# A change to a kernel

A Trainium2 kernel in raw Bass. Each change is traced through the code before it is run; then its result is given, and at the end why.

## The inputs

The reference program's inputs, by name, type and shape:

~~~text
x: float32 [32, 128, 512]
itok_B_0_7: int32 [32]
itok_B_0_8: int32 [32]
condB_tauraws: float32 [32]
cond_256: float32 [32, 128]
condB_bn2: float32 [32]
cond_1024: float32 [32, 512]
condB_zX: float32 [32]
condB_zY: float32 [32]
condB_zR: float32 [32]
L0_cond_weight: float32 [8, 512, 512]
L0_cond_bias: float32 [8, 512]
L1_cond_W1: float32 [10, 512, 128]
L1_cond_b1: float32 [10, 128]
L1_cond_W2: float32 [10, 128, 512]
L1_cond_b2: float32 [10, 512]
L1_cond_gamma: float32 [10, 512]
L1_cond_beta: float32 [10, 512]
L2_cond_tau_ctx: float32 []
L2_cond_Wg: float32 [512, 1024]
L2_cond_bg: float32 [512]
L2_cond_Wn1: float32 [128, 512]
L2_cond_bn1: float32 [128]
L2_cond_Wsoma: float32 [512, 512]
L2_cond_bsoma: float32 [512]
L2_cond_Wtemp: float32 [512, 512]
L2_cond_btemp: float32 [512]
L2_cond_Wout: float32 [512, 512]
L2_cond_gamma: float32 [512]
L2_cond_beta: float32 [512]
~~~

## The kernel

This version passes the check below. Parts that the changes do not touch are left out, as marked.

~~~python
import concourse.bass as bass
from concourse import mybir
from contextlib import ExitStack
def cond_resid_kernel(nc, x, subject, language, tau, wn2, bn2, blend, zx, zy, zr, l0_w, l0_b,
                      l1_w1, l1_b1, l1_w2, l1_b2, l1_gamma, l1_beta, tau_ctx, wg, bg, wn1, bn1,
                      wsoma, bsoma, wtemp, btemp, wout, l2_gamma, l2_beta, out):
    f32, f32r, bf16, i32 = mybir.dt.float32, mybir.dt.float32r, mybir.dt.bfloat16, mybir.dt.int32
    ALU, ACT, AX = mybir.AluOpType, mybir.ActivationFunctionType, mybir.AxisListType
    P = 128
    NB, T, C = x.shape
    NS = l0_w.shape[0]
    NL, _, H1 = l1_w1.shape
    D = tau.shape[0]
    HN = wn1.shape[0]
    CC = C // P
    Q = 8
    NK = T // Q
    KG = P // D
    NG = NK // KG
    QUAD = 32
# ... lines 21 to 24 left out
    with ExitStack() as ctx:
        def sb(name, shape, dt=f32):
            return ctx.enter_context(nc.sbuf_tensor(name, shape, dt))
        def sem(name):
            return ctx.enter_context(nc.semaphore(name))
# ... lines 30 to 42 stand in the diff
                            ("btemp", C), ("b1", H1), ("bn1", HN)):
            TB[name] = (at, width)
            at += width
        tables = sb("tables", [P, at], bf16)
        n_table = at
# ... lines 48 to 55 left out
        ident = sb("ident", [P, P])
        neigh = sb("neigh", [P, P])
        decay = sb("decay", [P, NK, D])
        spread = sb("spread", [P, KG, Q])
        blend_n = sb("blend_n", [P, C])
        vj = sb("vj", [P, Q, C], f32r)
# ... lines 62 to 65 left out
        zb = sb("zb", [P, 2, 4])
# ... lines 67 to 69 left out
        ids_sb = sb("ids_sb", [1, 2, NB], i32)
        n_work = 0
        plan = {}
# ... lines 73 to 97 stand in the diff
        st_c, mv_c, rs_c = sm[:, 16:22], sm[:, 24:26], sm[:, 28:31]
        prep = [n_table]
        def scratch(width, dt=f32):
            v = work[:, prep[0]:prep[0] + width]
# ... lines 102 to 108 stand in the diff
        idf = scratch(2 * NB).rearrange("p (z b) -> p z b", z=2)
        wn1_raw, wn2_raw, bl_raw = scratch(C), scratch(P), scratch(C)
        e_decay = scratch(NK * D, i32).rearrange("p (k d) -> p k d", k=NK)
        e_spread = scratch(Q * KG, i32).rearrange("p (k q) -> p k q", q=Q)
        e_spread_f = scratch(Q * KG).rearrange("p (k q) -> p k q", q=Q)
        e_j, e_p = scratch(Q, i32), scratch(1, i32)
        e_j_f, p_f, alpha_j, alpha_ctx = scratch(Q), scratch(1), scratch(Q), scratch(1)
# ... lines 116 to 124 stand in the diff
        B_XG, B_C, B_A1, B_MOD, B_WG, B_R0, B_A2, B_R1 = bank
        h1_ps, h1T_ps, mt_ps, mn_ps = (B_MOD[:, 0:HN], B_MOD[:, P:2 * P], B_MOD[:, 2 * P:3 * P],
# ... lines 127 to 129 left out
        ident_ready = sem("ident_ready")
        raw_loaded = [sem("raw_loaded_even"), sem("raw_loaded_odd")]
# ... lines 132 to 144 stand in the diff
        lna_ready = sem("lna_ready")
        expo_ready = sem("expo_ready")
        raw_decay = sem("raw_decay")
        blend_turned = sem("blend_turned")
        blend_soft = sem("blend_soft")
        blend_back = sem("blend_back")
# ... lines 151 to 162 stand in the diff
            ng1_ready xb_ready x2_ready x2T_turned ctx_ready x2hi_ready x2lo_ready ctxhi_ready ctxlo_ready
# ... lines 164 to 169 stand in the diff
        def transfers(b, par):
            return 8 * b + 16 - 8 * par
        def live(b):
            return not isinstance(b, int) or 0 <= b < NB
        def past(b, n):
            return not isinstance(b, int) or b >= n
# ... lines 176 to 185 left out
        NSLAB = NS + 5
        N_CONST = 11 + 3 * KG
        N_POOL = 6 + 4 + 3
# ... lines 189 to 200 stand in the diff
            with engine.Fori(2, NS - 1, 2) as k:
                slab(k, 0)
                slab(k + 1, 1)
        block = ctx.enter_context(nc.Block())
        @block.sync
# ... lines 206 to 275 stand in the diff
            with nc.allow_non_contiguous_dma(reason="small constant rows and columns"):
                def one(dst, src):
                    pool.dma_start(dst, src).then_inc(const_loaded, 16)
# ... lines 279 to 317 left out
            pool.wait_ge(pool_done, n_done)
            g_.affine_select(out=spread[:, :, :], in_=spread[:, :, :], compare_op=ALU.is_ge, fill=0.0, base=D - 1,
# ... lines 320 to 325 stand in the diff
            pool.wait_ge(consts_dve, 1)
            def add_terms(B, w):
                pool.wait_ge(S["p_ready"], NW * B + w + 1)
                at_ = 0
                for j in W_TILES[w]:
                    n = NK * (Q - j)
                    dst = pj[:, 0].rearrange("p (a t) -> p a t", a=CC)[:, :, NK * j:T]
# ... lines 333 to 391 left out
            steps(pool, step)
# ... lines 393 to 426 stand in the diff
            a_.activation(alpha_j, e_j_f, ACT.Exp, scale=lnat[:, D:D + 1]).then_inc(achain, 1)
# ... lines 428 to 433 stand in the diff
                if live(B):
# ... lines 435 to 438 left out
                if live(B):
                    act.wait_ge(S["h1_done"], B + 1)
                    if past(B, 1):
# ... lines 442 to 450 stand in the diff
                    if past(B, 1):
                        act.wait_ge(S["mod_done"], B)
                    a_.activation(h1T, h1T_ps, ACT.Copy).then_inc(S["h1T_ready"], 1)
# ... lines 454 to 458 left out
                if live(B):
# ... lines 460 to 467 left out
                    a_.activation(g, B_WG[:, :], ACT.Tanh, scale=0.5).then_inc(S["tg_ready"], 1)
                if live(Cr):
# ... lines 470 to 476 stand in the diff
                        act.wait_ge(S["p_ready"], NW * B)
                    a_.activation(gT.rearrange("p (a q k) -> p a q k", a=CC, q=Q),
                                  B_XG[:, :].rearrange("p (a k q) -> p a q k", a=CC, q=Q), ACT.Copy).then_inc(S["gT_ready"], 1)
# ... lines 480 to 521 left out
                if live(Cr):
                    act.wait_ge(S["x3_ready"], Cr + 1)
                    if past(Cr, 1):
                        act.wait_ge(S["fin_ready"], Cr)
                    a_.activation(sq, x3, ACT.Square).then_inc(S["sq_ready"], 1)
            steps(act, step)
# ... lines 528 to 557 stand in the diff
                dve.wait_ge(dchain, done[0])
            for r in range(KG):
                link(v_.memset(lo_rows[r * D:(r + 1) * D, :], float(r % 2)))
            dve.wait_ge(rows_loaded, 27 * 16)
# ... lines 562 to 582 stand in the diff
            v_.tensor_scalar(subj_hot[:, :], idf[:, 0], p_f, None, ALU.is_equal).then_inc(hot_ready, 1)
# ... lines 584 to 586 left out
            link(v_.scalar_tensor_tensor(zt[:, :, 0], zraw[:, 1], -2.0, zt[:, :, 0], ALU.mult, ALU.add))
            link(v_.tensor_copy(zt[:, :, 1], zraw[:, 1]))
# ... lines 589 to 594 stand in the diff
            v_.tensor_tensor(bl_t, bl_ps, bl_m.unsqueeze(2).to_broadcast([P, CC, D]), ALU.subtract).then_inc(blend_shift, 1)
            dve.wait_ge(blend_exp, 1)
            link(v_.tensor_reduce(out=bl_m, in_=bl_t, op=ALU.add, axis=AX.X))
            link(v_.reciprocal(bl_m, bl_m))
# ... lines 599 to 613 stand in the diff
                v_.bn_stats(st, src).then_inc(S[f"st{n}_ready"], 1)
# ... lines 615 to 642 left out
            def step(i, par):
                A, B, Cr = i + 2, i + 1, i
                if live(Cr):
                    dve.wait_ge(S["tn_turned"], Cr + 1)
                    dve.wait_ge(S["acc_ready"], (Q - 1) * (Cr + 1))
                    if past(Cr, 1):
                        dve.wait_ge(S["gate_done"], Cr)
# ... lines 650 to 655 stand in the diff
                if live(B):
                    dve.wait_ge(S["mt_ready"], B + 1)
                    v_.tensor_scalar(m, mt, 0.25, 0.5, ALU.mult, ALU.add).then_inc(S["m_ready"], 1)
# ... lines 659 to 661 left out
                    v_.tensor_tensor(ms[:, :].rearrange("p (q k) -> p q k", q=Q), m.rearrange("p (k q) -> p q k", q=Q),
# ... lines 663 to 668 stand in the diff
                    dve.wait_ge(S["gT_ready"], B + 1)
                    for w in range(2):
# ... lines 671 to 680 stand in the diff
                if live(Cr):
                    dve.wait_ge(S["out_done"], Cr + 1)
# ... lines 683 to 727 left out
                if live(Cr):
                    dve.wait_ge(S["lap_done"], Cr + 1)
                    dve.wait_ge(S["nb_ready"], Cr + 1)
                    dve.wait_ge(S["nbe_ready"], Cr + 1)
# ... lines 732 to 740 stand in the diff
            mm = nc.tensor.matmul
            def turn(dst, src, n=CC):
                for a in range(n):
                    ins = nc.tensor.transpose(dst[:, a * P:(a + 1) * P], src[:, a * P:(a + 1) * P], ident[:, :])
                return ins
            def whole(dst, lhs, rhs, blocks=range(CC), start=False):
# ... lines 747 to 791 stand in the diff
                if w == 1 and past(B, 1):
                    pe.wait_ge(S["u_ready"], NG * B)
# ... lines 794 to 805 left out
            def state(B, s_):
# ... lines 807 to 812 left out
                mm(state_bank[s_][:, :], amat[:, s_ * KG:(s_ + 1) * KG, :].rearrange("p k d -> p (k d)"), g,
                   start=True, stop=True).then_inc(S["state_done"], 1)
# ... lines 815 to 821 stand in the diff
                pe.wait_ge(S["u_ready"], NG * (B + 1))
                for s_ in range(NG):
                    ins = mm(B_WG[s_ * QUAD:(s_ + 1) * QUAD, :], spread[:, :, :].rearrange("p k q -> p (k q)"), u[:, s_],
                             start=True, stop=True, tile_position=(0, s_ * QUAD))
                    ins.then_inc(S["spread_done"], 1)
            def step(i, par):
                A, B, Cr = i + 2, i + 1, i
                if live(B):
                    pe.wait_ge(S["x2hi_ready"], B + 1)
# ... lines 831 to 837 stand in the diff
                        pe.wait_ge(S["lap_ready"], Cr)
# ... lines 839 to 866 stand in the diff
                if live(B):
                    pe.wait_ge(S["m_ready"], B + 1)
# ... lines 869 to 920 stand in the diff
# ... lines 921 to 964 left out
~~~

## The check

Each version is built for the chip and then run in the instruction-level simulator with its race detector on. The run must end, and the outputs must be finite and agree with the reference within bounds. A version can fail by a data race, a semaphore race, a deadlock, NaN or inf, wrong values, a read of memory that it has not written, or a refusal by the build. The simulator fills memory that was never written with NaN and refuses most reads of bytes that still belong to an earlier tile. The race detector takes semaphore waits and drains, with what follows from them, as order. Queue order serves between TensorE's matmuls and transposes, except in the row-tile case below; on another engine it does not order a compute instruction's write after an earlier compute instruction's read, whatever the distance. It also counts as data races, when nothing orders them, two engines on one PSUM bank and 32-partition quadrant, reads included; two matmuls from different row tiles of one tiling mode into one bank and quadrant; and two Pool instructions in which different Q7 cores both read or both write the same 16 partitions, the cores being counted from each operand's start partition. A wait on an engine's compute instruction covers its earlier compute instructions. Most reads of SBUF or PSUM bytes last written under another tensor's name are refused, padding included.

## Change 1, to the kernel above

~~~diff
--- before.py
+++ after.py
@@ -30,13 +30,14 @@
         wg_r = sb("wg_r", [P, 2, 2 * CC, C], f32r)
         wsoma_r = sb("wsoma_r", [P, 2, CC, C], f32r)
         wn1_r = sb("wn1_r", [P, 2, CC, HN], f32r)
-        wtemp_t = sb("wtemp_t", [P, CC, C])
-        wout_t = sb("wout_t", [P, CC, C])
+        wtemp_r = sb("wtemp_r", [P, 2, CC, C], f32r)
+        wout_r = sb("wout_r", [P, 2, CC, C], f32r)
         wn2_t = sb("wn2_t", [P, P])
-        w0_t = sb("w0_t", [P, 2, CC, C])
-        w1_t = sb("w1_t", [P, 2, CC, H1])
-        w2_t = sb("w2_t", [P, 2, C])
+        w0_t = sb("w0_t", [P, CC, C])
+        w1_t = sb("w1_t", [P, CC, H1])
+        w2_t = sb("w2_t", [P, C])
         l0_wt_dram = nc.dram_tensor("l0_wt_dram", (NS, P, CC * C), f32, kind="Internal").ap()
+        PART_ROW = (0, 2 * QUAD, 3 * QUAD)
         TB = {}
         at = 0
         for name, width in (("b0", C), ("b2", C), ("gamma", C), ("beta", C), ("bg", C), ("bsoma", C),
@@ -73,25 +74,25 @@
         for name, width in (("actT", C), ("x1", C), ("h", H1), ("hT", H1), ("y", C),
                             ("n1", C), ("xb", C), ("x2", C), ("ctxT", C), ("g", C), ("gT", C), ("h1", HN),
                             ("h1T", HN), ("mt", T), ("m", T), ("amat", C), ("pj", 3 * C),
-                            ("u", NG * C), ("tempT", C), ("tn", C), ("soma", C), ("sg", C), ("sgT", C),
-                            ("x3", C), ("x2b", 2 * C), ("sq", C), ("nb", C), ("fin", 2 * C),
-                            ("mix", P), ("mixt", P), ("mixi", P), ("small", 64), ("x", 2 * C)):
+                            ("u", NG * C), ("tempT", C), ("tn", C), ("soma", C),
+                            ("x3", C), ("x2b", 2 * C), ("sq", C), ("nb", C), ("fin", C),
+                            ("mix", P), ("mixt", P), ("mixi", P), ("small", 64), ("x", C)):
             plan[name] = (n_work, width)
             n_work += width
         work = sb("work", [P, n_work])
         def buf(name):
             o, w = plan[name]
             return work[:, o:o + w]
-        x_sb = buf("x").rearrange("p (a c) -> p a c", a=2)
+        x_sb, fin = buf("x"), buf("fin")
         actT, x1, h, hT, y, n1, xb, x2 = (buf(n) for n in ("actT", "x1", "h", "hT", "y", "n1", "xb", "x2"))
         ctxT, g, gT, h1, h1T, mt, m = (buf(n) for n in ("ctxT", "g", "gT", "h1", "h1T", "mt", "m"))
         amat = buf("amat").rearrange("p (k d) -> p k d", d=D)
         pj = buf("pj").rearrange("p (w c) -> p w c", w=3)
         u = buf("u").rearrange("p (a c) -> p a c", a=NG)
-        tempT, tn, soma, sg, sgT, x3 = (buf(n) for n in ("tempT", "tn", "soma", "sg", "sgT", "x3"))
+        tempT, tn, soma, x3 = (buf(n) for n in ("tempT", "tn", "soma", "x3"))
+        sg = tempT
         x2b = buf("x2b").rearrange("p (a c) -> p a c", a=2)
         sq, nb = buf("sq"), buf("nb")
-        fin = buf("fin").rearrange("p (a c) -> p a c", a=2)
         mix, mixt, mixi = buf("mix"), buf("mixt"), buf("mixi")
         sm = buf("small")
         st_a, mv_a, rs_a = sm[:, 0:6], sm[:, 8:10], sm[:, 12:15]
@@ -102,7 +103,9 @@
             prep[0] += width
             assert prep[0] <= plan["x"][0]
             return v.bitcast(dt) if dt is not f32 else v
-        wt_buf = scratch(CC * C).rearrange("p (a c) -> p a c", a=CC)
+        wt_buf = scratch(2 * CC * C).rearrange("p (b a c) -> p b a c", b=2, a=CC)
+        vtmp = wt_buf.rearrange("p b a c -> p (b a) c")
+        raw_slab = [scratch(CC * C).rearrange("p (a c) -> p a c", a=CC), w0_t[:, :, :]]
         lnat, lnat2 = scratch(D + 2), scratch(D + 2)
         zraw = scratch(3 * NB).rearrange("p (z b) -> p z b", z=3)
         idr = scratch(2 * NB, i32).rearrange("p (z b) -> p z b", z=2)
@@ -116,9 +119,10 @@
         bl_m = scratch(CC)
         bl_t = scratch(CC * D).rearrange("p (a d) -> p a d", a=CC)
         bl_rep = scratch(CC * KG * D).rearrange("p (a r d) -> p a r d", a=CC, r=KG)
-        vtmp = scratch(C)
         x2h = sb("x2h", [P, 2, C], f32r)
         ctxh = sb("ctxh", [P, 2, C], f32r)
+        temph = sb("temph", [P, 2, C], f32r)
+        sgh = ctxh
         ms = sb("ms", [P, T], f32r)
         msh = sb("msh", [P, T], f32r)
         bank = [ctx.enter_context(nc.psum_tensor(f"bank{i}", [P, C], f32)) for i in range(8)]
@@ -132,13 +136,12 @@
         slab_turned = sem("slab_turned")
         act_evac = sem("act_evac")
         dve_evac = sem("dve_evac")
-        wt_stored = sem("wt_stored")
+        wt_stored = [sem("wt_stored_even"), sem("wt_stored_odd")]
         const_loaded = sem("const_loaded")
         ids_loaded = sem("ids_loaded")
         rows_zeroed = sem("rows_zeroed")
         rows_loaded = sem("rows_loaded")
         iota_ready = sem("iota_ready")
-        iota2_ready = sem("iota2_ready")
         pool_done = sem("pool_done")
         dchain = sem("dve_step_done")
         achain = sem("act_step_done")
@@ -151,12 +154,14 @@
         blend_shift = sem("blend_shift")
         blend_exp = sem("blend_exp")
         wn_turned = sem("wn_turned")
-        wn_hi = sem("wn_hi")
+        blend_copied = sem("blend_copied")
+        vj_full = sem("vj_full")
+        vj_hi = sem("vj_hi")
+        vj_lo = sem("vj_lo")
         consts_dve = sem("consts_dve")
         hot_ready = sem("hot_ready")
         zt_ready = sem("zt_ready")
-        S = {n: [sem(n + "_even"), sem(n + "_odd")] for n in ("x_loaded", "w0_loaded", "w1_loaded", "w2_loaded",
-                                                              "out_stored")}
+        S = {n: sem(n) for n in ("x_loaded", "w0_loaded", "w1_loaded", "w2_loaded", "out_stored")}
         names = """subj_set lang_set zb_set mix_set
             xT_turned xT_ready l0_done x1_ready x1T_turned x1T_ready h_done h_ready hT_turned hT_ready
             l1_done y_ready st1_ready mv1_ready ve1_ready rs1_ready nm1_ready n1_ready gamma_done beta_done
@@ -164,6 +169,7 @@
             h1_done h1_ready h1T_turned h1T_ready mod_done mt_ready m_ready msh_ready ms_ready mn_turned
             amat_ready wg_done tg_ready g_ready gT_turned gT_ready w_done p_ready acc_ready soma_done
             soma_ready state_done u_ready spread_done tn_ready tn_turned temp_ready x2b_ready gate_done gate_ready sg_ready
+            temphi_ready templo_ready sgTlo_ready
             sgT_turned sgT_ready out_done st2_ready mv2_ready ve2_ready rs2_ready nm2_ready n2_ready
             ng2_ready x3_ready sq_ready nb_ready nbe_ready lap_done lap_ready fin_ready""".split()
         S.update({n: sem(n) for n in names})
@@ -189,12 +195,10 @@
         ACC_AT = {j: n for n, j in enumerate(j for js in W_TILES for j in js if j)}
         def slab_bank(par, a):
             return bank[4 * par + a][:, :]
-        def evacuated(k):
-            half = CC // 2
-            if not isinstance(k, int) or k < NS:
-                return half * (k + 1)
-            m_ = k - NS + 1
-            return half * NS + CC * min(m_, 3) + half * max(m_ - 3, 0)
+        def act_copies(k):
+            return CC * (k + 1) + (0 if not isinstance(k, int) or k < NS else 2)
+        def dve_copies(k):
+            return CC * (k + 1 - NS) + 1
         def slabs(engine, slab):
             slab(0, 0)
             slab(1, 1)
@@ -206,70 +210,60 @@
         def _(sp):
             with nc.allow_non_contiguous_dma(reason="small constant rows and columns"):
                 def load_slab(k, par, src):
-                    if not isinstance(k, int) or k >= 2:
+                    if past(k, 2):
                         sp.wait_ge(slab_turned, (k - 1) * CC)
-                    sp.dma_start(w0_t[:, par], src.rearrange("(a p) c -> p a c", p=P)).then_inc(raw_loaded[par], 16)
+                    sp.dma_start(raw_slab[par], src.rearrange("(a p) c -> p a c", p=P)).then_inc(raw_loaded[par], 16)
+                def store_slab(k, par):
+                    sp.wait_ge(act_evac, act_copies(k))
+                    sp.dma_start(l0_wt_dram[bass.ds(k, 1)].rearrange("a p c -> (a p) c"),
+                                 wt_buf[:, par].rearrange("p a c -> p (a c)")).then_inc(wt_stored[par], 16)
+                load_slab(0, 0, l0_w[0])
+                load_slab(1, 1, l0_w[1])
                 sp.dma_start(ids_sb[0:1, 0, :], subject.rearrange("(a b) -> a b", a=1)).then_inc(ids_loaded, 16)
                 sp.dma_start(ids_sb[0:1, 1, :], language.rearrange("(a b) -> a b", a=1)).then_inc(ids_loaded, 16)
-                load_slab(0, 0, l0_w[0])
-                load_slab(1, 1, l0_w[1])
-                sp.wait_ge(rows_zeroed, 1)
-                stage = work[:, 0:n_table]
-                for part in range(3):
-                    r = QUAD * part
-                    for name, src, n in (("b0", l0_b, NS), ("b1", l1_b1, NL), ("b2", l1_b2, NL),
-                                         ("gamma", l1_gamma, NL), ("beta", l1_beta, NL)):
-                        o, w = TB[name]
-                        sp.dma_start(stage[r:r + n, o:o + w], src).then_inc(rows_loaded, 16)
-                    for name, src in (("bg", bg), ("bsoma", bsoma), ("btemp", btemp), ("bn1", bn1)):
-                        o, w = TB[name]
-                        sp.dma_start(stage[r:r + 1, o:o + w], src.rearrange("(a c) -> a c", a=1)).then_inc(rows_loaded, 16)
-                def store_slab(k):
-                    sp.wait_ge(act_evac, evacuated(k))
-                    sp.wait_ge(dve_evac, evacuated(k))
-                    sp.dma_start(l0_wt_dram[bass.ds(k, 1)].rearrange("a p c -> (a p) c"),
-                                 wt_buf.rearrange("p a c -> p (a c)")).then_inc(wt_stored, 16)
                 with sp.Fori(2, NS - 1, 2) as k:
                     for par in range(2):
                         load_slab(k + par, par, l0_w[bass.ds(k + par, 1)].rearrange("a o c -> (a o) c"))
-                        store_slab(k - 2 + par)
+                        store_slab(k - 2 + par, par)
                 for m_, src in enumerate(slab_sources()):
                     load_slab(NS + m_, (NS + m_) % 2, src)
                     if m_ < 2:
-                        store_slab(NS - 2 + m_)
+                        store_slab(NS - 2 + m_, m_)
                 sp.wait_ge(ids_loaded, 2 * 16)
-                sp.wait_ge(wt_stored, 16 * NS)
-                sp.wait_ge(slab_turned, NSLAB * CC)
-                def load_row(b, par):
-                    if past(b, 2):
-                        sp.wait_ge(S["l0_done"], b - 1)
-                        sp.wait_ge(S["h_done"], b - 1)
-                        sp.wait_ge(S["l1_done"], b - 1)
-                        sp.wait_ge(S["x1_ready"], b - 1)
-                    sp.dma_start(x_sb[:, par], x[bass.ds(b, 1)].rearrange("a t c -> (a t) c")).then_inc(S["x_loaded"][par], 16)
+                for par in range(2):
+                    sp.wait_ge(wt_stored[par], 8 * NS)
+                sp.wait_ge(slab_turned, (NSLAB - 1) * CC)
+                def load_row(b):
                     s_id = sp.value_load(ids_sb[0:1, 0, bass.ds(b, 1)], min_val=0, max_val=NS - 1)
                     l_id = sp.value_load(ids_sb[0:1, 1, bass.ds(b, 1)], min_val=0, max_val=NL - 1)
-                    sp.dma_start(w0_t[:, par].rearrange("p a c -> p (a c)"),
-                                 l0_wt_dram[bass.ds(s_id, 1)].rearrange("a p c -> (a p) c")).then_inc(S["w0_loaded"][par], 16)
-                    sp.dma_start(w1_t[:, par], l1_w1[bass.ds(l_id, 1)].rearrange("l (a p) h -> p (l a) h", p=P)).then_inc(S["w1_loaded"][par], 16)
-                    sp.dma_start(w2_t[:, par], l1_w2[bass.ds(l_id, 1)].rearrange("l h c -> (l h) c")).then_inc(S["w2_loaded"][par], 16)
-                def store_row(b, par):
+                    if past(b, 1):
+                        sp.wait_ge(S["l0_done"], b)
+                    sp.dma_start(w0_t[:, :, :].rearrange("p a c -> p (a c)"),
+                                 l0_wt_dram[bass.ds(s_id, 1)].rearrange("a p c -> (a p) c")).then_inc(S["w0_loaded"], 16)
+                    if past(b, 1):
+                        sp.wait_ge(S["x1_ready"], b)
+                    sp.dma_start(x_sb, x[bass.ds(b, 1)].rearrange("a t c -> (a t) c")).then_inc(S["x_loaded"], 16)
+                    if past(b, 1):
+                        sp.wait_ge(S["h_done"], b)
+                    sp.dma_start(w1_t[:, :, :], l1_w1[bass.ds(l_id, 1)].rearrange("l (a p) h -> p (l a) h", p=P)).then_inc(S["w1_loaded"], 16)
+                    if past(b, 1):
+                        sp.wait_ge(S["l1_done"], b)
+                    sp.dma_start(w2_t[:, :], l1_w2[bass.ds(l_id, 1)].rearrange("l h c -> (l h) c")).then_inc(S["w2_loaded"], 16)
+                def store_row(b):
                     sp.wait_ge(S["fin_ready"], b + 1)
-                    sp.dma_start(out[bass.ds(b, 1)].rearrange("a t c -> (a t) c"), fin[:, par]).then_inc(S["out_stored"][par], 16)
+                    sp.dma_start(out[bass.ds(b, 1)].rearrange("a t c -> (a t) c"), fin).then_inc(S["out_stored"], 16)
                 def step(i, par):
                     if live(i + 2):
-                        load_row(i + 2, par)
+                        load_row(i + 2)
                     if live(i - 1):
-                        store_row(i - 1, 1 - par)
+                        store_row(i - 1)
                 steps(sp, step)
-                store_row(NB - 1, 1)
-                for par in range(2):
-                    sp.wait_ge(S["out_stored"][par], transfers(NB - 2 + par, par))
+                store_row(NB - 1)
+                sp.wait_ge(S["out_stored"], 16 * NB)
         @block.gpsimd
         def _(pool):
             g_ = nc.gpsimd
             g_.memset(ident[:, :], 0.0).then_inc(pool_done, 1)
-            g_.memset(work[:, 0:n_table], 0.0).then_inc(rows_zeroed, 1)
             pool.wait_ge(pool_done, 1)
             g_.affine_select(out=ident[:, :], in_=ident[:, :], compare_op=ALU.not_equal, fill=1.0, base=0,
                              pattern=[[-1, P]], channel_multiplier=1).then_inc(ident_ready, 1)
@@ -320,6 +314,10 @@
                              pattern=[[D, KG], [0, Q]], channel_multiplier=-1).then_inc(pool_done, 1)
             n_done += 1
             assert n_done == N_POOL
+            pool.wait_ge(pool_done, n_done)
+            for j in range(Q):
+                pool.wait_ge(vj_hi, j + 1)
+                g_.tensor_tensor(vj[P // 2:P, j], vtmp[P // 2:P, j], vj[P // 2:P, j].bitcast(f32), ALU.subtract).then_inc(vj_lo, 1)
             pool.wait_ge(hot_ready, 2)
             pool.wait_ge(zt_ready, 1)
             pool.wait_ge(pool_done, n_done)
@@ -393,34 +391,33 @@
         @block.scalar
         def _(act):
             a_ = nc.scalar
+            with nc.allow_non_contiguous_dma(reason="small constant rows"):
+                act.wait_ge(rows_zeroed, 1)
+                stage = work[:, 0:n_table]
+                for r in PART_ROW:
+                    for name, src, n in (("b0", l0_b, NS), ("b1", l1_b1, NL), ("b2", l1_b2, NL),
+                                         ("gamma", l1_gamma, NL), ("beta", l1_beta, NL)):
+                        o, w = TB[name]
+                        act.dma_start(stage[r:r + n, o:o + w], src).then_inc(rows_loaded, 16)
+                    for name, src in (("bg", bg), ("bsoma", bsoma), ("btemp", btemp), ("bn1", bn1)):
+                        o, w = TB[name]
+                        act.dma_start(stage[r:r + 1, o:o + w], src.rearrange("(a c) -> a c", a=1)).then_inc(rows_loaded, 16)
             def slab(k, par):
-                if past(k, 1):
-                    act.wait_ge(wt_stored, 16 * k)
-                for a in range(2):
-                    act.wait_ge(slab_turned, k * CC + a + 1)
-                    a_.activation(wt_buf[:, a], slab_bank(par, a), ACT.Copy).then_inc(act_evac, 1)
-            slabs(act, slab)
-            for s_ in range(5):
-                k = NS + s_
+                if past(k, 2):
+                    act.wait_ge(wt_stored[par], transfers(k - 2, par))
                 for a in range(CC):
                     act.wait_ge(slab_turned, k * CC + a + 1)
-                    src = slab_bank(k % 2, a)
-                    if s_ < 2:
-                        a_.activation(wg_r[:, 0, s_ * CC + a], src, ACT.Copy).then_inc(act_evac, 1)
-                    elif s_ == 2:
-                        a_.activation(wsoma_r[:, 0, a], src, ACT.Copy).then_inc(act_evac, 1)
-                    elif a < 2:
-                        dst, f = ((wtemp_t, 1.0), (wout_t, 0.5))[s_ - 3]
-                        a_.activation(dst[:, a], src, ACT.Copy, scale=f).then_inc(act_evac, 1)
-            act.wait_ge(wn_turned, 1)
-            a_.activation(wn1_r[:, 0].rearrange("p a h -> p (a h)"), bank[0][:, :], ACT.Copy).then_inc(wn_hi, 1)
-            a_.activation(wn2_t[:, :], bank[1][:, 0:P], ACT.Copy).then_inc(wn_hi, 1)
+                    a_.activation(wt_buf[:, par, a], slab_bank(par, a), ACT.Copy).then_inc(act_evac, 1)
+            slabs(act, slab)
             act.wait_ge(const_loaded, N_CONST * 16)
             a_.activation(lnat2, lnat, ACT.Abs).then_inc(achain, 1)
             act.wait_ge(achain, 1)
             a_.activation(lnat2, lnat2, ACT.Exp, scale=-1.0).then_inc(achain, 1)
             act.wait_ge(achain, 2)
             a_.activation(lnat2, lnat2, ACT.Ln, bias=1.0).then_inc(achain, 1)
+            act.wait_ge(wn_turned, 1)
+            a_.activation(wn1_r[:, 0].rearrange("p a h -> p (a h)"), bank[0][:, :], ACT.Copy).then_inc(act_evac, 1)
+            a_.activation(wn2_t[:, :], bank[1][:, 0:P], ACT.Copy).then_inc(act_evac, 1)
             act.wait_ge(expo_ready, 1)
             a_.activation(decay[:, :, :], decay[:, :, :], ACT.Exp).then_inc(raw_decay, 1)
             a_.activation(spread[:, :, :], e_spread_f, ACT.Exp, scale=lnat[:, D:D + 1]).then_inc(raw_decay, 1)
@@ -428,6 +425,15 @@
             a_.activation(alpha_ctx, lnat[:, D + 1:D + 2], ACT.Exp).then_inc(achain, 1)
             act.wait_ge(blend_shift, 1)
             a_.activation(bl_t, bl_t, ACT.Exp).then_inc(blend_exp, 1)
+            for s_, dst in enumerate((wg_r[:, 0, 0:CC], wg_r[:, 0, CC:2 * CC], wsoma_r[:, 0], wtemp_r[:, 0], wout_r[:, 0])):
+                k = NS + s_
+                for a in range(CC):
+                    act.wait_ge(slab_turned, k * CC + a + 1)
+                    a_.activation(dst[:, a], slab_bank((k + 1) % 2, a), ACT.Copy, scale=(0.5 if s_ == 4 else 1.0)).then_inc(act_evac, 1)
+                if s_ == 1:
+                    for j in range(Q):
+                        act.wait_ge(vj_full, j + 1)
+                        a_.activation(vj[:, j], vtmp[:, j], ACT.Copy).then_inc(vj_hi, 1)
             act.wait_ge(consts_dve, 1)
             def step(i, par):
                 A, B, Cr = i + 2, i + 1, i
@@ -442,9 +448,10 @@
                         act.wait_ge(S["h1T_turned"], B)
                     a_.activation(h1, h1_ps, ACT.Gelu).then_inc(S["h1_ready"], 1)
                 if live(Cr):
+                    act.wait_ge(S["temp_ready"], Cr + 1)
+                    a_.activation(temph[:, 0], tempT, ACT.Copy).then_inc(S["temphi_ready"], 1)
                     act.wait_ge(S["gate_done"], Cr + 1)
-                    if past(Cr, 1):
-                        act.wait_ge(S["sgT_turned"], Cr)
+                    act.wait_ge(S["templo_ready"], Cr + 1)
                     a_.activation(sg, B_C[:, :], ACT.Tanh, scale=0.5).then_inc(S["gate_ready"], 1)
                 if live(B):
                     act.wait_ge(S["h1T_turned"], B + 1)
@@ -470,7 +477,7 @@
                     act.wait_ge(S["sgT_turned"], Cr + 1)
                     if past(Cr, 1):
                         act.wait_ge(S["out_done"], Cr)
-                    a_.activation(sgT, B_C[:, :], ACT.Copy).then_inc(S["sgT_ready"], 1)
+                    a_.activation(sgh[:, 0], B_C[:, :], ACT.Copy).then_inc(S["sgT_ready"], 1)
                 if live(B):
                     act.wait_ge(S["gT_turned"], B + 1)
                     if past(B, 1):
@@ -528,30 +535,8 @@
         @block.vector
         def _(dve):
             v_ = nc.vector
-            def slab(k, par):
-                if past(k, 1):
-                    dve.wait_ge(wt_stored, 16 * k)
-                for a in (2, 3):
-                    dve.wait_ge(slab_turned, k * CC + a + 1)
-                    v_.tensor_copy(wt_buf[:, a], slab_bank(par, a)).then_inc(dve_evac, 1)
-            slabs(dve, slab)
-            for s_ in range(5):
-                k = NS + s_
-                for a in range(CC):
-                    src = slab_bank(k % 2, a)
-                    if s_ < 3:
-                        hi, lo = ((wg_r[:, 0, s_ * CC + a], wg_r[:, 1, s_ * CC + a]) if s_ < 2 else
-                                  (wsoma_r[:, 0, a], wsoma_r[:, 1, a]))
-                        dve.wait_ge(act_evac, 2 * NS + CC * s_ + a + 1)
-                        v_.tensor_tensor(lo, src, hi.bitcast(f32), ALU.subtract).then_inc(dve_evac, 1)
-                    elif a >= 2:
-                        dve.wait_ge(slab_turned, k * CC + a + 1)
-                        dst, f = ((wtemp_t, 1.0), (wout_t, 0.5))[s_ - 3]
-                        v_.tensor_scalar(dst[:, a], src, f, None, ALU.mult).then_inc(dve_evac, 1)
-            dve.wait_ge(wn_hi, 1)
-            v_.tensor_tensor(wn1_r[:, 1].rearrange("p a h -> p (a h)"), bank[0][:, :],
-                             wn1_r[:, 0].rearrange("p a h -> p (a h)").bitcast(f32), ALU.subtract).then_inc(dchain, 1)
-            done = [1]
+            v_.memset(work[:, 0:n_table], 0.0).then_inc(rows_zeroed, 1)
+            done = [0]
             def link(ins):
                 ins.then_inc(dchain, 1)
                 done[0] += 1
@@ -562,21 +547,11 @@
             stage = work[:, 0:n_table]
             link(v_.tensor_copy(tables[:, :], stage))
             for part in (1, 2):
-                rows = slice(QUAD * part, QUAD * (part + 1))
-                for _ in range(part):
-                    link(v_.tensor_tensor(stage[rows], stage[rows], tables[rows, :], ALU.subtract))
-                    link(v_.tensor_copy(tables[rows, :], stage[rows]))
+                rows = slice(PART_ROW[part], P)
+                link(v_.tensor_tensor(stage[rows], stage[rows], tables[rows, :], ALU.subtract))
+                link(v_.tensor_copy(tables[rows, :], stage[rows]))
             dve.wait_ge(const_loaded, N_CONST * 16)
-            dve.wait_ge(achain, 3)
             dve.wait_ge(iota_ready, 4)
-            link(v_.tensor_scalar(lnat, lnat, 0.0, None, ALU.max))
-            link(v_.tensor_tensor(lnat, lnat, lnat2, ALU.add))
-            link(v_.tensor_scalar(lnat, lnat, -1.0, None, ALU.mult))
-            link(v_.tensor_scalar(decay[:, :, :], e_decay, 0.0, None, ALU.max))
-            link(v_.tensor_tensor(decay[:, :, :], decay[:, :, :],
-                                  lnat[:, 0:D].unsqueeze(1).to_broadcast([P, NK, D]), ALU.mult))
-            link(v_.tensor_copy(e_spread_f, e_spread))
-            v_.tensor_copy(e_j_f, e_j).then_inc(expo_ready, 1)
             link(v_.tensor_copy(idf, idr))
             link(v_.tensor_scalar(e_p, e_p, QUAD - 1, None, ALU.bitwise_and))
             link(v_.tensor_copy(p_f, e_p))
@@ -589,6 +564,18 @@
             link(v_.tensor_copy(zt[:, :, 2], zraw[:, 0]))
             v_.tensor_scalar(zt[:, :, 3], zraw[:, 2], -1.0, None, ALU.mult).then_inc(zt_ready, 1)
             link(v_.tensor_scalar(bn2_c[:, :], bn2_c[:, :], 0.5, None, ALU.mult))
+            dve.wait_ge(achain, 3)
+            link(v_.tensor_scalar(lnat, lnat, 0.0, None, ALU.max))
+            link(v_.tensor_tensor(lnat, lnat, lnat2, ALU.add))
+            link(v_.tensor_scalar(lnat, lnat, -1.0, None, ALU.mult))
+            link(v_.tensor_scalar(decay[:, :, :], e_decay, 0.0, None, ALU.max))
+            link(v_.tensor_tensor(decay[:, :, :], decay[:, :, :],
+                                  lnat[:, 0:D].unsqueeze(1).to_broadcast([P, NK, D]), ALU.mult))
+            link(v_.tensor_copy(e_spread_f, e_spread))
+            v_.tensor_copy(e_j_f, e_j).then_inc(expo_ready, 1)
+            dve.wait_ge(act_evac, act_copies(NS - 1) + 1)
+            v_.tensor_tensor(wn1_r[:, 1].rearrange("p a h -> p (a h)"), bank[0][:, :],
+                             wn1_r[:, 0].rearrange("p a h -> p (a h)").bitcast(f32), ALU.subtract).then_inc(dve_evac, 1)
             dve.wait_ge(blend_turned, 1)
             bl_ps = bank[2][:, 0:CC * D].rearrange("p (a d) -> p a d", a=CC)
             link(v_.tensor_reduce(out=bl_m, in_=bl_ps, op=ALU.max, axis=AX.X))
@@ -599,15 +586,24 @@
             for r in range(KG):
                 v_.tensor_tensor(bl_rep[:, :, r], bl_t, bl_m.unsqueeze(2).to_broadcast([P, CC, D]), ALU.mult).then_inc(blend_soft, 1)
             dve.wait_ge(blend_back, 1)
-            link(v_.tensor_copy(blend_n[:, :], bank[3][:, :]))
+            v_.tensor_copy(blend_n[:, :], bank[3][:, :]).then_inc(blend_copied, 1)
             dve.wait_ge(achain, 5)
+            dve.wait_ge(blend_copied, 1)
+            for par in range(2):
+                dve.wait_ge(wt_stored[par], 8 * NS)
             for j in range(Q):
-                link(v_.tensor_scalar(vtmp, blend_n[:, :], alpha_j[:, j:j + 1], None, ALU.mult))
-                link(v_.tensor_copy(vj[:, j], vtmp))
-                link(v_.tensor_tensor(vj[P // 2:P, j], vtmp[P // 2:P], vj[P // 2:P, j].bitcast(f32), ALU.subtract))
+                v_.tensor_scalar(vtmp[:, j], blend_n[:, :], alpha_j[:, j:j + 1], None, ALU.mult).then_inc(vj_full, 1)
+            for s_, w_ in enumerate((wg_r[:, :, 0:CC], wg_r[:, :, CC:2 * CC], wsoma_r, wtemp_r, wout_r)):
+                k = NS + s_
+                for a in range(CC):
+                    dve.wait_ge(act_evac, act_copies(k - 1) + (2 if s_ == 0 else 0) + a + 1)
+                    v_.scalar_tensor_tensor(w_[:, 1, a], slab_bank((k + 1) % 2, a), (0.5 if s_ == 4 else 1.0),
+                                            w_[:, 0, a].bitcast(f32), ALU.mult, ALU.subtract).then_inc(dve_evac, 1)
             link(v_.memset(ctx_decay[:, :, :], 1.0))
             link(v_.tensor_scalar(ctx_decay[:, :, :], ctx_decay[:, :, :], alpha_ctx, None, ALU.mult))
             dve.wait_ge(pool_done, N_POOL)
+            dve.wait_ge(vj_lo, Q)
+            dve.wait_ge(dve_evac, dve_copies(NSLAB - 1))
             v_.memset(ctx_decay[:, :, 0:1], 0.0).then_inc(consts_dve, 1)
             dve.wait_ge(consts_dve, 1)
             def stats(src, st, n, b):
@@ -650,6 +646,8 @@
                     v_.tensor_tensor(tempT.rearrange("p (a k q) -> p a k q", a=CC, q=Q),
                                      B_C[:, :].rearrange("p (a k q) -> p a k q", a=CC, q=Q),
                                      pj[:, 0].rearrange("p (a q k) -> p a k q", a=CC, q=Q), ALU.add).then_inc(S["temp_ready"], 1)
+                    dve.wait_ge(S["temphi_ready"], Cr + 1)
+                    v_.tensor_tensor(temph[:, 1], tempT, temph[:, 0].bitcast(f32), ALU.subtract).then_inc(S["templo_ready"], 1)
                     dve.wait_ge(S["gate_ready"], Cr + 1)
                     dve.wait_ge(S["soma_ready"], Cr + 1)
                     v_.scalar_tensor_tensor(sg, sg, 1.0, soma, ALU.add, ALU.mult).then_inc(S["sg_ready"], 1)
@@ -663,6 +661,10 @@
                                      msh[:, :].bitcast(f32).rearrange("p (k q) -> p q k", q=Q), ALU.subtract).then_inc(S["ms_ready"], 1)
                     dve.wait_ge(S["tg_ready"], B + 1)
                     v_.scalar_tensor_tensor(g, g, 1.0, x2, ALU.add, ALU.mult).then_inc(S["g_ready"], 1)
+                if live(Cr):
+                    dve.wait_ge(S["sgT_ready"], Cr + 1)
+                    v_.tensor_tensor(sgh[:, 1], B_C[:, :], sgh[:, 0].bitcast(f32), ALU.subtract).then_inc(S["sgTlo_ready"], 1)
+                if live(B):
                     dve.wait_ge(S["mn_turned"], B + 1)
                     v_.tensor_tensor(amat, decay[:, :, :], mn_ps[:, 0:D].unsqueeze(1).to_broadcast([P, NK, D]), ALU.mult).then_inc(S["amat_ready"], 1)
                 if live(B):
@@ -671,10 +673,10 @@
                         chunk_terms(B, w)
                 if live(A):
                     dve.wait_ge(S["l0_done"], A + 1)
-                    dve.wait_ge(S["x_loaded"][par], transfers(A, par))
+                    dve.wait_ge(S["x_loaded"], 16 * (A + 1))
                     if past(A, 1):
                         dve.wait_ge(S["xb_ready"], A)
-                    v_.tensor_tensor(x1, B_A2[:, :], x_sb[:, par], ALU.add).then_inc(S["x1_ready"], 1)
+                    v_.tensor_tensor(x1, B_A2[:, :], x_sb, ALU.add).then_inc(S["x1_ready"], 1)
                 if live(B):
                     for w in range(2, NW - 1):
                         chunk_terms(B, w)
@@ -732,9 +734,9 @@
                     v_.scalar_tensor_tensor(nb, nb, zb[:, par, 2:3], B_C[:, :], ALU.mult, ALU.add).then_inc(S["lap_ready"], 1)
                     dve.wait_ge(S["lap_ready"], Cr + 1)
                     dve.wait_ge(S["sq_ready"], Cr + 1)
-                    if past(Cr, 2):
-                        dve.wait_ge(S["out_stored"][par], transfers(Cr - 2, par))
-                    v_.scalar_tensor_tensor(fin[:, par], sq, zb[:, par, 3:4], nb, ALU.mult, ALU.add).then_inc(S["fin_ready"], 1)
+                    if past(Cr, 1):
+                        dve.wait_ge(S["out_stored"], 16 * Cr)
+                    v_.scalar_tensor_tensor(fin, sq, zb[:, par, 3:4], nb, ALU.mult, ALU.add).then_inc(S["fin_ready"], 1)
             steps(dve, step)
         @block.tensor
         def _(pe):
@@ -747,45 +749,55 @@
                 for a in blocks:
                     ins = mm(dst, lhs[:, a * P:(a + 1) * P], rhs[:, a], start=(start and a == 0), stop=(a == CC - 1))
                 return ins
-            def split_hi(dst, lhs, rhs, first=0, blocks=range(CC)):
+            def split_hi(dst, lhs, rhs, first=0, blocks=range(CC), start=False):
                 for a in blocks:
                     for part in range(2):
-                        mm(dst, lhs[:, 0, a * P:(a + 1) * P], rhs[:, part, first + a], start=False, stop=False)
+                        ins = mm(dst, lhs[0][:, a * P:(a + 1) * P], rhs[:, part, first + a],
+                                 start=(start and a + part == 0), stop=False)
+                return ins
             def split_lo(dst, lhs, rhs, first=0, blocks=range(CC), stop=False):
                 for a in blocks:
-                    ins = mm(dst, lhs[:, 1, a * P:(a + 1) * P], rhs[:, 0, first + a], start=False, stop=(stop and a == CC - 1))
+                    ins = mm(dst, lhs[1][:, a * P:(a + 1) * P], rhs[:, 0, first + a], start=False, stop=(stop and a == CC - 1))
                 return ins
             def split(dst, lhs, rhs, first=0, blocks=range(CC), stop=False):
                 split_hi(dst, lhs, rhs, first, blocks)
                 return split_lo(dst, lhs, rhs, first, blocks, stop)
+            sg_parts, temp_parts = (sgh[:, 0], sgh[:, 1]), (temph[:, 0], temph[:, 1])
+            x2_parts, ctx_parts = (x2h[:, 0], x2h[:, 1]), (ctxh[:, 0], ctxh[:, 1])
             pe.wait_ge(ident_ready, 1)
-            def slab(k, par):
+            def slab(k, par, banks):
                 pe.wait_ge(raw_loaded[par], transfers(k, par))
-                if past(k, 2):
-                    pe.wait_ge(act_evac, evacuated(k - 2))
-                    pe.wait_ge(dve_evac, evacuated(k - 2))
-                raw = w0_t[:, par]
                 for a in range(CC):
                     for o in range(CC):
-                        ins = nc.tensor.transpose(slab_bank(par, a)[:, o * P:(o + 1) * P], raw[:, o, a * P:(a + 1) * P], ident[:, :])
+                        ins = nc.tensor.transpose(slab_bank(banks, a)[:, o * P:(o + 1) * P],
+                                                  raw_slab[par][:, o, a * P:(a + 1) * P], ident[:, :])
                     ins.then_inc(slab_turned, 1)
-            slabs(pe, slab)
-            for k in range(NS, NSLAB):
-                slab(k, k % 2)
+            def l0_slab(k, par):
+                if past(k, 2):
+                    pe.wait_ge(act_evac, act_copies(k - 2))
+                slab(k, par, par)
+            slabs(pe, l0_slab)
             pe.wait_ge(const_loaded, N_CONST * 16)
-            pe.wait_ge(act_evac, evacuated(NSLAB - 1))
-            pe.wait_ge(dve_evac, evacuated(NSLAB - 1))
+            pe.wait_ge(act_evac, act_copies(NS - 2))
             turn(bank[0], wn1_raw)
             nc.tensor.transpose(bank[1][:, 0:P], wn2_raw, ident[:, :]).then_inc(wn_turned, 1)
             for a in range(CC):
                 ins = nc.tensor.transpose(bank[2][:, a * D:(a + 1) * D], bl_raw[0:D, a * P:(a + 1) * P], ident[0:D, 0:D])
             ins.then_inc(blend_turned, 1)
+            pe.wait_ge(act_evac, act_copies(NS - 1))
+            slab(NS, NS % 2, 1)
             pe.wait_ge(blend_soft, KG)
             for a in range(CC):
                 ins = nc.tensor.transpose(bank[3][:, a * P:(a + 1) * P], bl_rep[:, a].rearrange("p r d -> p (r d)"), ident[:, :])
             ins.then_inc(blend_back, 1)
+            pe.wait_ge(blend_copied, 1)
+            slab(NS + 1, (NS + 1) % 2, 0)
+            for k in range(NS + 2, NSLAB):
+                pe.wait_ge(act_evac, act_copies(k - 2))
+                pe.wait_ge(dve_evac, dve_copies(k - 2))
+                slab(k, k % 2, (k + 1) % 2)
+            pe.wait_ge(act_evac, act_copies(NSLAB - 1))
             pe.wait_ge(consts_dve, 1)
-            pe.wait_ge(wn_hi, 2)
             def chunk_weights(B, w):
                 if w == 0 and past(B, 1):
                     pe.wait_ge(S["u_ready"], NG * B - 2)
@@ -815,7 +827,7 @@
             def soma_part(B, blocks):
                 if blocks[0] == 0:
                     mm(B_MOD[:, :], ones[:, :], table("bsoma"), start=True, stop=False)
-                ins = split(B_MOD[:, :], x2h, wsoma_r, blocks=blocks, stop=True)
+                ins = split(B_MOD[:, :], x2_parts, wsoma_r, blocks=blocks, stop=True)
                 if blocks[-1] == CC - 1:
                     ins.then_inc(S["soma_done"], 1)
             def spread_states(B):
@@ -831,7 +843,7 @@
                     if past(B, 1):
                         pe.wait_ge(S["soma_ready"], B)
                     mm(h1_ps, ones[:, :], table("bn1"), start=True, stop=False)
-                    split_hi(h1_ps, x2h, wn1_r)
+                    split_hi(h1_ps, x2_parts, wn1_r)
                 if live(Cr):
                     pe.wait_ge(S["tn_ready"], Cr + 1)
                     if past(Cr, 1):
@@ -839,28 +851,30 @@
                     turn(B_C, tn).then_inc(S["tn_turned"], 1)
                 if live(B):
                     pe.wait_ge(S["x2lo_ready"], B + 1)
-                    split_lo(h1_ps, x2h, wn1_r, stop=True).then_inc(S["h1_done"], 1)
+                    split_lo(h1_ps, x2_parts, wn1_r, stop=True).then_inc(S["h1_done"], 1)
                     mm(B_WG[:, :], ones[:, :], table("bg"), start=True, stop=False)
-                    split(B_WG[:, :], x2h, wg_r)
-                if live(Cr):
-                    pe.wait_ge(S["temp_ready"], Cr + 1)
+                    split(B_WG[:, :], x2_parts, wg_r)
+                if live(Cr):
+                    pe.wait_ge(S["temphi_ready"], Cr + 1)
                     mm(B_C[:, :], ones[:, :], table("btemp"), start=True, stop=False)
-                    whole(B_C[:, :], tempT, wtemp_t).then_inc(S["gate_done"], 1)
+                    split_hi(B_C[:, :], temp_parts, wtemp_r)
+                    pe.wait_ge(S["templo_ready"], Cr + 1)
+                    split_lo(B_C[:, :], temp_parts, wtemp_r, stop=True).then_inc(S["gate_done"], 1)
                 if live(B):
                     pe.wait_ge(S["h1_ready"], B + 1)
                     nc.tensor.transpose(h1T_ps, h1, ident[:, :]).then_inc(S["h1T_turned"], 1)
                 if live(A):
-                    pe.wait_ge(S["x_loaded"][par], transfers(A, par))
+                    pe.wait_ge(S["x_loaded"], 16 * (A + 1))
                     if past(A, 1):
                         pe.wait_ge(S["ng1_ready"], A)
-                    turn(B_A1, x_sb[:, par]).then_inc(S["xT_turned"], 1)
+                    turn(B_A1, x_sb).then_inc(S["xT_turned"], 1)
                 if live(B):
                     pe.wait_ge(S["ctxhi_ready"], B + 1)
                     pe.wait_ge(S["ctxlo_ready"], B + 1)
-                    split(B_WG[:, :], ctxh, wg_r, CC, range(2))
+                    split(B_WG[:, :], ctx_parts, wg_r, CC, range(2))
                     pe.wait_ge(S["h1T_ready"], B + 1)
                     mm(mt_ps, wn2_t[:, :], h1T, start=True, stop=True).then_inc(S["mod_done"], 1)
-                    split(B_WG[:, :], ctxh, wg_r, CC, range(2, CC), stop=True).then_inc(S["wg_done"], 1)
+                    split(B_WG[:, :], ctx_parts, wg_r, CC, range(2, CC), stop=True).then_inc(S["wg_done"], 1)
                 if live(Cr):
                     pe.wait_ge(S["sg_ready"], Cr + 1)
                     turn(B_C, sg).then_inc(S["sgT_turned"], 1)
@@ -869,52 +883,52 @@
                     nc.tensor.transpose(mn_ps, m, ident[:, :]).then_inc(S["mn_turned"], 1)
                 if live(A):
                     pe.wait_ge(S["xT_ready"], A + 1)
-                    pe.wait_ge(S["w0_loaded"][par], transfers(A, par))
+                    pe.wait_ge(S["w0_loaded"], 16 * (A + 1))
                     pe.wait_ge(S["subj_set"], A + 1)
                     if past(A, 1):
                         pe.wait_ge(S["xb_ready"], A)
                     mm(B_A2[:, :], subj_rows[:, :], table("b0"), start=True, stop=False)
-                    whole(B_A2[:, :], actT, w0_t[:, par], (0,))
+                    whole(B_A2[:, :], actT, w0_t, (0,))
                 if live(B):
                     pe.wait_ge(S["g_ready"], B + 1)
                     turn(B_XG, g).then_inc(S["gT_turned"], 1)
                 for a in range(1, CC):
                     if live(A):
-                        ins = whole(B_A2[:, :], actT, w0_t[:, par], (a,))
+                        ins = whole(B_A2[:, :], actT, w0_t, (a,))
                         if a == CC - 1:
                             ins.then_inc(S["l0_done"], 1)
                     if live(B) and a > 1:
                         chunk_weights(B, a - 2)
                 if live(Cr):
-                    pe.wait_ge(S["sgT_ready"], Cr + 1)
-                    whole(B_C[:, :], sgT, wout_t, (0,), start=True)
+                    pe.wait_ge(S["sgTlo_ready"], Cr + 1)
+                    split_hi(B_C[:, :], sg_parts, wout_r, blocks=(0, 1), start=True)
                 if live(B):
                     chunk_weights(B, 2)
                 if live(A):
                     pe.wait_ge(S["x1_ready"], A + 1)
                     turn(B_A1, x1).then_inc(S["x1T_turned"], 1)
                 if live(Cr):
-                    whole(B_C[:, :], sgT, wout_t, (1,))
+                    split_hi(B_C[:, :], sg_parts, wout_r, blocks=(2, 3))
                 if live(B):
                     chunk_weights(B, 3)
                 if live(A):
                     pe.wait_ge(S["x1T_ready"], A + 1)
-                    pe.wait_ge(S["w1_loaded"][par], transfers(A, par))
+                    pe.wait_ge(S["w1_loaded"], 16 * (A + 1))
                     pe.wait_ge(S["lang_set"], A + 1)
                     mm(B_A1[:, 0:H1], lang_rows[:, :], table("b1"), start=True, stop=False)
-                    whole(B_A1[:, 0:H1], actT, w1_t[:, par]).then_inc(S["h_done"], 1)
-                if live(Cr):
-                    whole(B_C[:, :], sgT, wout_t, (2,))
+                    whole(B_A1[:, 0:H1], actT, w1_t).then_inc(S["h_done"], 1)
+                if live(Cr):
+                    split_lo(B_C[:, :], sg_parts, wout_r, blocks=(0, 1))
                 if live(A):
                     pe.wait_ge(S["h_ready"], A + 1)
                     nc.tensor.transpose(B_A1[:, H1:2 * H1], h, ident[:, :]).then_inc(S["hT_turned"], 1)
                 if live(Cr):
-                    whole(B_C[:, :], sgT, wout_t, (3,)).then_inc(S["out_done"], 1)
+                    split_lo(B_C[:, :], sg_parts, wout_r, blocks=(2, 3), stop=True).then_inc(S["out_done"], 1)
                 if live(A):
                     pe.wait_ge(S["hT_ready"], A + 1)
-                    pe.wait_ge(S["w2_loaded"][par], transfers(A, par))
+                    pe.wait_ge(S["w2_loaded"], 16 * (A + 1))
                     mm(B_A2[:, :], lang_rows[:, :], table("b2"), start=True, stop=False)
-                    mm(B_A2[:, :], hT, w2_t[:, par], start=False, stop=True).then_inc(S["l1_done"], 1)
+                    mm(B_A2[:, :], hT, w2_t[:, :], start=False, stop=True).then_inc(S["l1_done"], 1)
                     mm(B_A1[:, :], lang_rows[:, :], table("gamma"), start=True, stop=True).then_inc(S["gamma_done"], 1)
                 if live(B):
                     chunk_weights(B, NW - 1)
~~~

### Trace

1. Hunks in order.
   - Tiles: `wtemp_r`, `wout_r` and `temph` hold hi/lo halves. `w0_t`, `w1_t`, `w2_t`, `x_sb` and `fin` become single-buffered. `PART_ROW = (0, 64, 96)`.
   - Plan: `sg = tempT`, `sgh = ctxh`, `sgT` removed.
   - Scratch: `wt_buf` doubled, `vtmp` laid over it, `raw_slab[1]` is `w0_t`.
   - Semaphores: `wt_stored` per parity; `blend_copied`, `vj_full/hi/lo`, `temphi/templo/sgTlo_ready` added; row loads unpaired. New `act_copies`, `dve_copies`.
   - SP: new load and store order.
   - Pool: loses the stage memset, gains the `vj` low halves.
   - ACT: issues the row DMAs, evacuates every slab, then the hi copies.
   - DVE: memset of stage, moved preparation, lo halves, two lo steps in the loop, single `fin`.
   - PE: slab bank order, `split_*` taking parts, gate and output as splits.

2. Space. In floats per partition, the weights change by +2048 +2048 -2048 -512 -512 = +1024. `work` loses `sg`, `sgT` (1024), `fin` (512) and `x` (512), so -2048; `temph` adds 1024. The net is 0.
   With C=512, D=32 and T=128, `plan["x"][0]` is 14528. Scratch is 3840 + 4096 + 2048 + 68 + 7·NB + 1152 + 512 + 64 + 27 + 644 = 12451 + 7·NB. The assert holds up to NB = 296.

3. Tables. Rows 0, 64 and 96 get 9 DMAs each, 27 in all, matching `27 * 16`. The DMAs follow `rows_zeroed`. The hi copy covers every row. Part 1 on rows 64:128 leaves lo; part 2 on 96:128 leaves the third term; 32:64 stays zero.
   Does the one-hot selector match? `e_p & 31` makes it hot in every quadrant, and the zero quadrant adds nothing. `ones` and `table()` are left out; `ones[:, :]` by name serves any row set. The starts 64 (64 rows) and 96 (32 rows) are the same for both SBUF inputs.

4. First slabs. SP loads slabs 0 and 1 unconditionally. Load 2 waits `slab_turned >= 4`, which is slab 0 turned. ACT slab 2 waits `wt_stored[0] >= transfers(0,0)` = 16; slab 3 waits `transfers(1,1)` = 16. PE slab 2 waits `act_evac >= 4`. A middle k has the same offsets, since `act_copies` with a register gives CC·(k+1). Each parity semaphore has one store in flight, because store k needs copies that waited for store k-2. At the end each holds (NS/2)·16 = 8·NS, as waited.

5. Bank reuse at the tail. `turn(bank[0], wn1_raw)` waits `act_copies(NS-2)`, so banks 0-3 are free. Slab NS goes to banks 4-7 after `act_copies(NS-1)`. Slab NS+1 goes to banks 0-3 after `blend_copied`. Is ACT's read of bank 1 covered? PE waited `blend_soft`, which follows DVE's `blend_exp` wait, and ACT issued that Exp after the `wn2_t` copy; a wait on a compute instruction covers the engine's earlier compute instructions. DVE's reads of banks 0, 2 and 3 precede `blend_copied`.
   Slabs NS+2 to NS+4 wait both engines at k-2. `dve_copies(NS)` is 5: one wn1 low plus four.

6. Could ACT and DVE read one bank at once? ACT's hi copy a of slab NS raises `act_evac` to 4·NS + 2 + a + 1, exactly DVE's wait. Later slabs wait 4k + 2 + a + 1. For wn1, DVE waits 4·NS + 1. Each DVE read follows ACT's read of that bank, so no pair is unordered.

7. `vj`. DVE writes `vtmp` after both `wt_stored` waits, so the DMA reads of `wt_buf` have ended, and after `achain` 5 (3 plus two alphas). ACT copies after `vj_full`; Pool subtracts after `vj_hi`.
   Pool's operands all start at partition 64, so its cores are counted alike. The other Pool accesses are separated: `pool_done` precedes the loop, and the step's Pool work waits `consts_dve`, which follows `vj_lo >= Q`. All operands are SBUF.

8. Does preparation deadlock? DVE needs `achain` 3, then `act_evac` for wn1; ACT supplies both before waiting `expo_ready`, which DVE issues before its wn1 wait. ACT's `vj_full` wait comes after slab NS+1. DVE wrote all eight `vtmp` terms before its low-half loop, so no cycle forms. PE slab NS+2 needs slab NS copies only.

9. Row loads. `w0_t` for row 0 waits (NSLAB-1)·CC. Slab NS+3 was the last in `w0_t` (odd), and that count includes it. Slab NS+4 is in scratch, not in `x_sb`. For row b, `w0_t` waits `l0_done` b; `x_sb` waits `x1_ready` b, which follows both the DVE read and, through `l0_done`, the PE transpose; `w1_t` and `w2_t` wait their consumers. The counts 16·(A+1) are therefore unambiguous.
   SP step i needs `l1_done` i+2, from step i-1, then stores row i-1. DVE's `fin` for Cr waits 16·Cr, met by that store.

10. `sg = tempT`. ACT overwrites it after `gate_done`, whose PE work waited `temphi_ready`, and after `templo_ready`. That covers ACT's and DVE's reads. The next DVE write of `tempT` follows DVE's own `sgT_ready` wait; ACT gave that after `sgT_turned`, so PE's read has ended. The removed ACT wait is thus replaced. `temph` is rewritten after `gate_done` and `templo_ready` of the row before.

11. `sgh = ctxh`. ACT writes `sgh[:, 0]` after `sgT_turned`. PE issued that turn after both ctx splits, and PE's matmuls complete in program order, as the Trainium skill states in "TensorE: Matmul & The Clock Gate".
    Can the next ctx halves arrive while the output matmuls still read? Their writers are left out. The printed order has `out_done` ahead of row A's `l1_done` on PE, and A's ctx derives from that result, so the wait chain contains `out_done`. DVE's `sgh[:, 1]` waits `sgT_ready`, and PE waits `sgTlo_ready`.

12. `B_C`. DVE reads it for `sgTlo` after ACT's copy; PE restarts it only after `sgTlo_ready`. The gate group starts with `btemp`. The output group starts at a=0, part=0 and covers hi·hi, hi·lo, lo·hi for all four blocks, stopping at a=3. The 0.5 scale is on both halves of `wout_r`: DVE forms 0.5·src - hi. Other groups between use other banks.

13. Step order. DVE's temp needs `tn_turned`; ACT reaches temphi after h1, which PE completes before waiting temphi. DVE's `sgTlo` wait needs ACT past mt and tg, already served by PE. PE's later `mn_turned` needs only the earlier `m_ready`. No cycle appears, and in the last step `live(B)` drops out cleanly.

14. Weighing. No printed line gives a fault. The riskiest new access is ACT's write of `sgh[:, 0]` over `ctxh`, closed by `act.wait_ge(S["sgT_turned"], Cr + 1)` for old reads; the return direction rests on the PE order before `l1_done`. Residual doubt lies in the hidden ctx writers and the hidden table helper. A pass is forecast.

Verdict before the run: it passes the check (chance of passing: 80 in 100).

### Result

The version passed the check.

## Why change 1 passed

A near version failed with a data race:

~~~text
RaceCondition: Serialization hazard (Pool instruction with Q7 core 4 reading SBUF partitions 64-79 then Pool instruction with Q7 core 0 reading SBUF partitions 64-79): the earlier instruction is Pool instruction #46 and engine Pool is only synchronized with Pool instructions through #45 when the current instruction issues; two Q7 cores both reading, or both writing, the same 16 SBUF partitions at the same time can corrupt data and hang the Pool engine (seen on trn2 hardware). Make the Pool engine wait for the earlier instruction's completion before it issues the current one.
Earlier instruction:
[cut]
~~~

From that version to this one:

~~~diff
--- before.py
+++ after.py
@@ -199,5 +199,5 @@
             return CC * (k + 1) + (0 if not isinstance(k, int) or k < NS else 2)
         def dve_copies(k):
-            return CC * (k + 1 - NS) + 2
+            return CC * (k + 1 - NS) + 1
         def slabs(engine, slab):
             slab(0, 0)
@@ -315,4 +315,5 @@
             n_done += 1
             assert n_done == N_POOL
+            pool.wait_ge(pool_done, n_done)
             for j in range(Q):
                 pool.wait_ge(vj_hi, j + 1)
~~~

The version passes most narrowly at Pool's new loop. Its subtraction starts at partition `P // 2` = 64, so Q7 core 0 takes partitions 64-79. The printed compute before it works on the whole of `spread[:, :, :]`, start 0, where core 4 takes 64-79. The message states the rule: two cores may not both read, or both write, the same 16 partitions at once, and Pool must wait for the earlier completion. The Trainium skill agrees that consecutive Pool instructions are no barrier between cores.

The line that keeps it right is the added `pool.wait_ge(pool_done, n_done)`, where `n_done` equals `N_POOL` = 13. The near version lacked it. `pool.wait_ge(vj_hi, j + 1)` waits for ACT, and in the near version nothing ordered instruction #46 with the loop. The message names #46 only by number; it is likely the last `affine_select` on `spread`.

Between the eight subtractions all operands start at 64. Step work waits for `consts_dve`, which follows `vj_lo` reaching Q.

The near version also had `+ 2` in `dve_copies`. The printed DVE code makes 1 + 20 = 21 increments of `dve_evac`, yet `dve_copies(NSLAB - 1)` would ask for 22. A hang there is likely, not run. With `+ 1` the count is 21.

The trace in hindsight. The forecast was right. Step 7 decided it: "`pool_done` precedes the loop" is the wait that the near version lacked, and "all start at partition 64" covers the loop itself. It did not spell out core 4 against core 0. Step 5 recounts `dve_copies(NS)` as 5; step 8 finds no cycle but does not total 21 for the last wait. Steps 3 and 11 rest partly on left-out lines: the table helper and the writers of `ctxh`. The pass settles for the checker that these are ordered and that the row selectors give right values; it settles nothing about the chip.

To carry over. When a Pool instruction starting at a partition other than 0 is added after full-height Pool work, compare which core takes each 16 partitions and find a wait on the earlier instruction's completion. When copies move between engines, total the increments against the final wait.
